# A change to a kernel

A Trainium2 kernel in Tile for eight cores. Each change is traced through the code before it is run; then its result is given, and at the end why.

## The inputs

From the reference program:

~~~python
kernel_name = 'mk_seq_postln_d1_jaxref_r8_e239b9'
~~~

The reference program's inputs, by name, type and shape, before any split over the cores:

~~~text
L0_attn_x: bfloat16 [4, 1024, 128]
L0_attn_W_attn: bfloat16 [384, 128]
L0_attn_b_attn: bfloat16 [384]
L0_attn_W_proj: bfloat16 [128, 128]
L0_attn_b_proj: bfloat16 [128]
L0_ffn_Wr: bfloat16 [128, 8]
L0_ffn_br: bfloat16 [8]
L0_ffn_W1: bfloat16 [8, 128, 512]
L0_ffn_b1: bfloat16 [8, 512]
L0_ffn_W2: bfloat16 [8, 512, 128]
L0_ffn_b2: bfloat16 [8, 128]
~~~

## The kernel

This version passes the check below.

~~~python
import math
from contextlib import ExitStack
import ml_dtypes
import numpy as np
import concourse.bass as bass
import concourse.tile as tile
from concourse import mybir
from concourse.kernels.custom_comms.operand import get_peer_info
from concourse.libnrt import ArmIdentity
F32 = mybir.dt.float32
BF16 = mybir.dt.bfloat16
ALU = mybir.AluOpType
ACTF = mybir.ActivationFunctionType
ENG = mybir.EngineType
PSUM = bass.MemoryType.PSUM
T, C, NH, HD, E, H = 1024, 128, 16, 8, 8, 512
NM = 4
NKB = 8
def input_shard_spec():
    return {"L0_attn_x": (("core_a", "core_b"), None, None)}
def _tables():
    theta = 1.0 / 10000.0 ** (2.0 * np.arange(HD // 2, dtype=np.float32) / HD)
    seq = np.arange(1, T + 1, dtype=np.float32)
    ang = np.einsum("n,d->nd", seq, theta).astype(np.float32)
    ang = np.concatenate([ang, ang], axis=-1)
    f = (np.cos(ang) + np.sin(ang)).astype(np.float32)
    fk = np.tile(f.T, (NH, 1))
    k = np.arange(128)[:, None]
    i = np.arange(64)[None, :]
    tri = np.stack([(2 * i + j >= k) for j in range(2)]).astype(np.float32)
    rmask = np.zeros((128, 4), np.float32)
    for p in range(128):
        rmask[p, (p // HD) % 4] = 1.0
    qpos = np.stack([2 * k + j + 256 * np.arange(NM)[None, :] for j in range(2)]).astype(np.float32)
    return np.ascontiguousarray(fk), tri, rmask, np.eye(128, dtype=np.float32), qpos
def phys_of_rank(arm, r):
    base = arm.logical - arm.logical % 8
    for k in range(128):
        a = ArmIdentity(k, n=128)
        if a.logical == base + r:
            return a.pa
    raise AssertionError
ORDER = (0, 3, 2, 1)
F = ORDER[0]
REST = ((2, 2), (4, 4)) if F == 0 else ((0, 4), (4, 2))
SENDS = (ORDER[:2], ORDER[2:3], ORDER[3:])
LIMIT = 70.0 ** 2 * HD
class Task:
    def __init__(self, eng, dur, fn, deps, prio, acq, rel, ready):
        self.eng, self.dur, self.fn, self.prio, self.acq, self.rel, self.ready = eng, dur, fn, prio, acq, rel, ready
        self.deps = [d for d in deps if d is not None]
        self.start = self.end = self.tok = self.alt = None
        self.whole = self.any = False
class Sched:
    WIN = 0.12
    YS = ("y0", "y1", "y2", "y3", "y4")
    def __init__(self, tokens, free):
        self.tokens = {k: [0.0] * n for k, n in tokens.items()}
        self.free = dict(free)
        self.tasks = []
        self.last = self.gate = None
        self.now = 0.0
    def add(self, eng, dur, fn, deps=(), prio=50.0, acq=(), rel=None, ready=0.0):
        t = Task(eng, dur, fn, deps, prio, acq, rel, ready)
        self.tasks.append(t)
        return t
    def slot(self, t, at=0.0):
        c = []
        for i, k in enumerate(t.acq):
            lo = at
            if k[0] == "y":
                if self.gate.start is None:
                    continue
                lo = max(at, self.gate.end + 0.22)
            if self.tokens[k]:
                c.append((max(min(self.tokens[k]), lo), i, k))
        return min(c) if c else None
    def est(self, t):
        e = max(self.free[t.eng], t.ready)
        if t.whole and len(self.tokens["h"]) < 2:
            return None
        for d in t.deps:
            if d.start is None:
                return None
            e = max(e, d.end + (0.13 if d.eng == t.eng == "DVE" else 0.0 if d.eng == t.eng else 0.3 if d.eng == "Pool" else 0.22))
        if t.acq:
            best = self.slot(t)
            if best is None:
                return None
            e = max(e, best[0])
        return e
    def run(self):
        left = list(self.tasks)
        self.tasks = []
        while left:
            by = {}
            for t in left:
                if t.alt and (t.any or self.gate.start is not None):
                    t.eng, t.dur = min(t.alt, key=lambda a: (self.free[a[0]] if self.free[a[0]] > self.now else self.now) + a[1])
                e = self.est(t)
                if e is not None:
                    by.setdefault(t.eng, []).append((e, t))
            assert by, "no task can run"
            pick = None
            for c in by.values():
                lo = min(e for e, _ in c)
                e, t = min(((e, t) for e, t in c if e <= lo + self.WIN), key=lambda x: (x[1].prio, x[0]))
                if pick is None or e < pick[0]:
                    pick = (e, t)
            e, t = pick
            self.now = max(self.now, e)
            left.remove(t)
            t.start = e
            if t.acq:
                k = self.slot(t, e)[2]
                self.tokens[k].remove(min(self.tokens[k]))
                t.tok = k
            r = t.fn(t)
            t.end = e + (r if isinstance(r, float) else t.dur)
            self.free[t.eng] = t.end
            if t.whole:
                for k in ("PE", "ACT", "DVE", "Pool"):
                    self.free[k] = max(self.free[k], t.end)
            if t.rel is not None:
                self.tokens[t.rel.tok].append(t.end + 0.22)
def kernel(tc, ins, outs):
    nc = tc.nc
    x_in = ins["L0_attn_x"][0]
    out = outs[0]
    fk_np, tri_np, rmask_np, id_np, qpos_np = _tables()
    fk_d = nc.inline_tensor(fk_np, name="fk_tab")
    tri_d = nc.inline_tensor(tri_np.astype(ml_dtypes.bfloat16), name="tri_tab")
    rmask_d = nc.inline_tensor(rmask_np, name="rmask_tab")
    id_d = nc.inline_tensor(id_np, name="id_tab")
    qpos_d = nc.inline_tensor(qpos_np, name="qpos_tab")
    jv = nc.sync.snap(nc.sync.partition_id() & 1)
    with ExitStack() as ctx:
        P = lambda name, bufs=1, **kw: ctx.enter_context(tc.tile_pool(name=name, bufs=bufs, **kw))
        cst = P("cst")
        wk = P("wk", 8)
        pp = P("pp", 18)
        hbp = P("hbp", 4)
        sl = P("sl", 1)
        ps_a = P("ps_a", 1, space=PSUM)
        ps_h = P("ps_h", 2, space=PSUM)
        s_ctx = ctx.enter_context(ExitStack())
        ps_2 = s_ctx.enter_context(tc.tile_pool(name="ps_2", bufs=2, space=PSUM))
        ps_1 = s_ctx.enter_context(tc.tile_pool(name="ps_1", bufs=1, space=PSUM))
        C1 = lambda shape, dt, name: cst.tile(shape, dt, name=name)
        xk = C1([128, NKB, C], BF16, "xk")
        wa = C1([128, 3, C], BF16, "wa")
        xq = C1([128, NM, C], BF16, "xq")
        idf = C1([128, 128], F32, "idf")
        fk = C1([128, T], F32, "fk")
        tri = C1([128, 64], BF16, "tri")
        ba = C1([128, 3], BF16, "ba")
        rmask = C1([128, 4], F32, "rmask")
        bv = C1([128, C], BF16, "bv")
        bp = C1([128, C], BF16, "bp")
        wp = C1([128, C], BF16, "wp")
        wr = C1([128, E], BF16, "wr")
        wr0 = C1([128, E], BF16, "wr0")
        w1 = C1([128, E, H], BF16, "w1")
        w1r = C1([128, E, H], BF16, "w1r")
        w2 = C1([128, E, 4, C], BF16, "w2")
        b2p = C1([128, C], BF16, "b2p")
        xv = x_in.rearrange("(m p two) c -> two p m c", two=2, p=128)
        f0, r0, r1 = 256 * F, 128 * REST[0][0], 128 * (REST[1][0] + REST[1][1])
        nc.sync.dma_start(out=xk[:, 2 * F:2 * F + 2, :], in_=x_in[f0:f0 + 256, :].rearrange("(k p) c -> p k c", p=128))
        nc.scalar.dma_start(out=wa[:], in_=ins["L0_attn_W_attn"].rearrange("(s o) c -> o s c", s=3))
        nc.sync.dma_start(out=fk[:, f0:f0 + 256], in_=fk_d[:, f0:f0 + 256])
        nc.sync.dma_start(out=tri[:], in_=tri_d[bass.ds(jv, 1)].squeeze(0))
        nc.sync.dma_start(out=xk[:, r0 // 128:r1 // 128, :], in_=x_in[r0:r1, :].rearrange("(k p) c -> p k c", p=128))
        nc.sync.dma_start(out=fk[:, r0:r1], in_=fk_d[:, r0:r1])
        nc.sync.dma_start(out=xq[:], in_=xv[bass.ds(jv, 1)].squeeze(0))
        nc.sync.dma_start(out=wp[:], in_=ins["L0_attn_W_proj"][:, :])
        nc.sync.dma_start(out=idf[:], in_=id_d[:, :])
        nc.sync.dma_start(out=w1[0:127], in_=ins["L0_ffn_W1"][:, 0:127, :].rearrange("e d h -> d e h"))
        nc.sync.dma_start(out=w1r[:], in_=ins["L0_ffn_W1"][:, 127, :].partition_broadcast(128))
        nc.sync.dma_start(out=w1[127:128, :, :], in_=ins["L0_ffn_b1"].rearrange("e (o h) -> o e h", o=1))
        nc.sync.dma_start(out=w2[:], in_=ins["L0_ffn_W2"].rearrange("e (p c) d -> p e c d", c=4))
        qpos = C1([128, NM], F32, "qpos")
        nc.sync.dma_start(out=qpos[:], in_=qpos_d[bass.ds(jv, 1)].squeeze(0))
        idb = C1([128, 128], BF16, "idb")
        zz = C1([128, 512], BF16, "zz")
        kTg = C1([128, 4, T], BF16, "kTg")
        vx = C1([128, NKB, NH, HD + 1], BF16, "vx")
        pd = [C1([128, NH, 128], BF16, f"pd{i}") for i in range(2)]
        xTb = [C1([128, C], BF16, f"xTb{m}") for m in range(NM)]
        gT = [C1([128, 128], BF16, f"gT{m}") for m in range(NM)]
        x1T = [C1([128, C], F32, f"x1T{m}") for m in range(NM)]
        mhalf = C1([128, 1], F32, "mhalf")
        eps = C1([128, 1], F32, "eps")
        hm = C1([128, NH], BF16, "hm")
        hone = C1([NH, 1], F32, "hone")
        land = [C1([128, 8, C], BF16, f"land{m}") for m in range(NM)]
        nc.vector.memset(zz[:], 0.0)
        for g in range(4):
            nc.vector.memset(kTg[:, g, f0:f0 + 256], 0.0)
        nc.vector.memset(pd[0][:], 0.0)
        nc.vector.memset(vx[:, 2 * F:2 * F + 2], 1.0)
        nc.gpsimd.memset(idb[:], 1.0)
        nc.gpsimd.memset(hm[:], 1.0)
        nc.gpsimd.memset(hone[:], 1.0)
        nc.gpsimd.affine_select(idb[:], idb[:], [[-1, 128]], ALU.is_equal, 0.0, base=0, channel_multiplier=1)
        with nc.allow_non_contiguous_dma("small bias columns"):
            nc.gpsimd.dma_start(out=ba[:], in_=ins["L0_attn_b_attn"].rearrange("(s o) -> o s", s=3))
        nc.gpsimd.dma_start(out=rmask[:], in_=rmask_d[:, :])
        nc.gpsimd.affine_select(hm[:], hm[:], [[-HD, NH]], ALU.is_ge, 0.0, base=0, channel_multiplier=1)
        nc.gpsimd.affine_select(hm[:], hm[:], [[HD, NH]], ALU.is_ge, 0.0, base=HD - 1, channel_multiplier=-1)
        nc.gpsimd.dma_start(out=bv[:], in_=ins["L0_attn_b_attn"][256:384].partition_broadcast(128))
        nc.gpsimd.dma_start(out=bp[:], in_=ins["L0_attn_b_proj"][:].partition_broadcast(128))
        nc.gpsimd.dma_start(out=wr[0:127], in_=ins["L0_ffn_Wr"][0:127, :])
        nc.gpsimd.dma_start(out=wr0[:], in_=ins["L0_ffn_Wr"][127, :].partition_broadcast(128))
        nc.gpsimd.dma_start(out=wr[127:128], in_=ins["L0_ffn_br"][:].rearrange("(o e) -> o e", o=1))
        nc.scalar.activation(pd[1][:].rearrange("p h q -> p (h q)").rearrange("p (a b) -> p a b", b=512),
                             zz[:].unsqueeze(1).to_broadcast([128, 4, 512]), ACTF.Copy)
        for b0, bn in REST:
            for g in range(4):
                nc.gpsimd.memset(kTg[:, g, 128 * b0:128 * (b0 + bn)], 0.0)
            nc.gpsimd.memset(vx[:, b0:b0 + bn], 1.0)
        nc.gpsimd.memset(b2p[:], 0.0)
        nc.gpsimd.dma_start(out=b2p[0:8, :], in_=ins["L0_ffn_b2"][:, :])
        for t in gT:
            nc.gpsimd.memset(t[:], 0.0)
        for t in xTb + x1T:
            nc.gpsimd.memset(t[96:128], 1.0)
        nc.gpsimd.memset(mhalf[:], -0.5)
        nc.gpsimd.memset(eps[:], 1e-5)
        baf = C1([128, 3], F32, "baf")
        wrf = C1([128, E], F32, "wrf")
        wT = C1([128, 3, C], BF16, "wT")
        wpT = C1([128, C], BF16, "wpT")
        xkT = C1([128, T], BF16, "xkT")
        kT = C1([128, T], BF16, "kT")
        qT = C1([128, 512], BF16, "qT")
        qm = C1([128, NM, 4, 128], BF16, "qm")
        xr = C1([128, NM, C], F32, "xr")
        nc.gpsimd.tensor_tensor(xr[:], xq[:], bp[:].unsqueeze(1).to_broadcast([128, NM, C]), op=ALU.add)
        nc.gpsimd.tensor_copy(wrf[:], wr[:])
        nc.gpsimd.tensor_tensor(wrf[0:127], wr[0:127], wr0[0:127], op=ALU.subtract)
        for t in land:
            nc.gpsimd.memset(t[:], 0.0)
        scale = 1.0 / math.sqrt(HD)
        warm = []
        def warm_up(n, w=512):
            if not warm:
                warm.append(ps_1.tile([128, 512], F32, name="warm", tag="s"))
            for _ in range(n):
                nc.tensor.matmul(warm[0][:, 0:w], zz[:, 0:128], zz[:, 0:w], start=True, stop=True)
        sc = Sched({"h": 2, "s2": 2, "s1": 1, "acc": 1, **{k: 1 for k in Sched.YS}},
                   {"PE": 3.3, "ACT": 3.9, "DVE": 3.0, "Pool": 17.0, "none": 0.0})
        psum = {"h": ps_h, "s2": ps_2, "s1": ps_1, "acc": ps_a}
        add = sc.add
        HY = ("h",) + Sched.YS
        XA, XB = 3.3, 6.0
        def ptile(t, shape, dt, name):
            if t.tok[0] == "y":
                if not psum.get("y"):
                    s_ctx.close()
                    psum["y"] = P("ps_y", 1, space=PSUM)
                t.tile = psum["y"].tile(shape, dt, name=name, tag=t.tok)
                return t.tile
            tag = {"h": "h", "acc": "acc"}.get(t.tok, "s")
            t.tile = psum[t.tok].tile(shape, dt, name=name, tag=tag)
            return t.tile
        def wt_fn(t):
            pt = ptile(t, [128, 3, C], BF16, "pt")
            for k in range(3):
                nc.tensor.transpose(pt[:, k, :], wa[:, k, :], idb[:])
        t_baf = add("DVE", 0.1, lambda t: nc.vector.tensor_copy(baf[:], ba[:]) and None, prio=0, ready=4.0)
        t_wt = add("PE", 0.3, wt_fn, prio=0, acq=("h",), ready=3.4)
        t_w = add("ACT", 0.37, lambda t: nc.scalar.copy(wT[:], t_wt.tile[:]) and None, [t_wt], 0, rel=t_wt)
        t_x, t_k, t_g, t_v, t_q = {}, {}, {}, {}, {}
        for n, ready in ((2, 3.7), (1, 5.2), (1, 6.4)):
            add("PE", 0.33 * n, lambda t, n=n: warm_up(n, 384), [t_wt], 15, ready=ready)
        def keys_T(k0, n, ready, prio):
            def fn(t):
                px = ptile(t, [128, 512], BF16, "px")
                for q in range(n):
                    nc.tensor.transpose(px[:, q * 128:(q + 1) * 128], xk[:, k0 + q, :], idb[:])
            a = add("PE", 0.07 * n, fn, prio=prio, acq=("h",), ready=ready)
            b = add("DVE", 0.07 * n + 0.07, lambda t: nc.vector.tensor_copy(
                xkT[:, k0 * 128:(k0 + n) * 128], a.tile[:, 0:n * 128]) and None, [a], prio, rel=a)
            for q in range(n):
                t_x[k0 + q] = b
        def keys_K(k0, n, prio, ready=0.0):
            w, sl = n * 128, slice(k0 * 128, (k0 + n) * 128)
            def fn(t):
                pk = ptile(t, [128, 512], F32, "pk")
                nc.tensor.matmul(pk[:, 0:w], wT[:, 1, :], xkT[:, sl], start=True, stop=True)
            a = add("PE", 0.066 * n, fn, [t_w] + [t_x[k0 + q] for q in range(n)], prio, acq=("h",))
            b = add("DVE", 0.13 * n + 0.13, lambda t: nc.vector.scalar_tensor_tensor(
                kT[:, sl], a.tile[:, 0:w], baf[:, 1:2], fk[:, sl], op0=ALU.add, op1=ALU.mult) and None,
                [a, t_baf], prio, rel=a, ready=ready)
            def gfn(t, g0):
                for g in (g0, g0 + 1):
                    r = slice(32 * g, 32 * g + 32)
                    nc.vector.tensor_copy(kTg[r, g, sl], kT[r, sl])
            c = [add("DVE", 0.065 * n + 0.14, lambda t, g0=g0: gfn(t, g0), [b], prio + 0.1 * g0) for g0 in (0, 2)]
            for q in range(n):
                t_k[k0 + q], t_g[k0 + q] = b, c
        def keys_V(k0, n, prio):
            def fn(t):
                pv = ptile(t, [128, 4, C], F32, "pv")
                for q in range(n):
                    nc.tensor.matmul(pv[:, q, :], xkT[:, (k0 + q) * 128:(k0 + q + 1) * 128], wT[:, 2, :], start=True, stop=True)
            a = add("PE", 0.068 * n, fn, [t_w] + [t_x[k0 + q] for q in range(n)], prio, acq=("h",))
            b = add("DVE", 0.14 * n + 0.07, lambda t: nc.vector.tensor_tensor(
                vx[:, k0:k0 + n, :, 0:HD],
                a.tile[:, 0:n].rearrange("p k (h d) -> p k h d", h=NH),
                bv[:].rearrange("p (h d) -> p h d", h=NH).unsqueeze(1).to_broadcast([128, n, NH, HD]),
                op=ALU.add) and None, [a], prio, rel=a, ready=5.0)
            for q in range(n):
                t_v[k0 + q] = b
        def queries(m, prio, act=False):
            def fn(t):
                pq = ptile(t, [128, 128], F32, "pq")
                nc.tensor.matmul(pq[:], wT[:, 0, :], xkT[:, bass.ds(jpe + 256 * m, 128, 2)], start=True, stop=True)
            sl = slice(128 * m, 128 * m + 128)
            a = add("PE", 0.07, fn, [t_w, t_x[2 * m], t_x[2 * m + 1]], prio, acq=("h",))
            b = add("DVE", 0.26, lambda t: nc.vector.scalar_tensor_tensor(
                qT[:, sl], a.tile[:], baf[:, 0:1], fk[:, bass.ds(jdv + 256 * m, 128, 2)],
                op0=ALU.add, op1=ALU.mult) and None, [a, t_baf], prio, rel=a)
            def mfn(t, rs):
                for r in rs:
                    if t.eng == "ACT":
                        nc.scalar.activation(qm[:, m, r, :], qT[:, sl], ACTF.Copy, scale=rmask[:, r:r + 1])
                    else:
                        nc.vector.tensor_scalar(qm[:, m, r, :], qT[:, sl], rmask[:, r:r + 1], None, op0=ALU.mult)
            if act:
                t_q[m] = [add("ACT", 0.87, lambda t: mfn(t, (0, 1, 2)), [b], prio), add("DVE", 0.17, lambda t: mfn(t, (3,)), [b], 1.15)]
            else:
                t_q[m] = [add("DVE", 0.65, lambda t: mfn(t, range(4)), [b], prio)]
        keys_T(2 * F, 2, XA, 0)
        queries(F, 0, act=True)
        keys_K(2 * F, 2, 1)
        keys_V(2 * F, 2, 6)
        if F == 0:
            keys_T(4, 4, XB, 2)
            queries(3, 3)
            keys_T(2, 2, XB, 4)
            keys_K(2, 2, 5, ready=7.5)
            keys_V(2, 2, 6.5)
            keys_K(4, 4, 7, ready=7.5)
            keys_V(4, 4, 8)
        else:
            keys_T(0, 4, XB, 2)
            keys_K(0, 4, 3, ready=7.5)
            keys_V(0, 4, 6.5)
            keys_T(4, 2, XB, 7)
            keys_K(4, 2, 7.5)
            keys_V(4, 2, 8)
        for i, m in enumerate(ORDER[1:]):
            if m not in t_q:
                queries(m, 12 + i)
        def wp_fn(t):
            nc.tensor.transpose(ptile(t, [128, C], BF16, "ptp")[:], wp[:], idb[:])
        a = add("PE", 0.07, wp_fn, prio=9, acq=("h",), ready=9.0)
        t_wp = add("DVE", 0.13, lambda t, a=a: nc.vector.tensor_copy(wpT[:], a.tile[:]) and None, [a], 9, rel=a)
        t_w1 = [add("DVE", 0.34, lambda t, e=e: (nc.vector if t.eng == "DVE" else nc.gpsimd).tensor_tensor(
            w1[0:127, e, :], w1[0:127, e, :], w1r[0:127, e, :], op=ALU.subtract) and None, prio=34, ready=17.0)
            for e in range(E)]
        for t in t_w1:
            t.alt, t.any = (("DVE", 0.34), ("Pool", 1.15)), True
        items = []
        for n, m in enumerate(ORDER):
            kbs = [0, 1, 2, 3, 6, 7, 4, 5] if n == 1 and m == 3 else [2 * m, 2 * m + 1] + list(range(2 * m))
            for kb in kbs:
                items += [(n, m, kb, g) for g in ((0, 2) if kb == 2 * m + 1 else range(4))]
        bursts, i = [], 0
        while i < len(items):
            k = (2, 2, 1)[len(bursts) % 3]
            bursts.append(items[i:i + k])
            i += k
        is_half = lambda it: it[2] == 2 * it[1] + 1
        def runs(burst):
            r, k = [], 0
            key = lambda it: (it[0], is_half(it))
            while k < len(burst):
                l = k
                while l < len(burst) and key(burst[l]) == key(burst[k]):
                    l += 1
                r.append((k, l))
                k = l
            return r
        accs, nleft, t_av = {}, {m: 0 for m in ORDER}, {m: [] for m in ORDER}
        prev_s, prev_e, half_av = None, None, {}
        live_s, live_p, live_y = [], [], []
        for i, burst in enumerate(bursts):
            def s_fn(t, burst=burst):
                s = ptile(t, [128, 2 if t.tok == "s2" else 1, 512], F32, "s")
                live_s.append(s)
                for k, (n, m, kb, g) in enumerate(burst):
                    ks = slice(kb * 128, (kb + 1) * 128)
                    if is_half(burst[k]):
                        for gi in range(2):
                            nc.tensor.matmul(s[:, k, 256 * gi:256 * gi + 256].rearrange("p (r q) -> p r q", r=4),
                                             kTg[:, g + gi, ks], qm[:, m, :, 64:128], start=True, stop=True)
                    else:
                        nc.tensor.matmul(s[:, k, :].rearrange("p (r q) -> p r q", r=4), kTg[:, g, ks], qm[:, m, :, :],
                                         start=True, stop=True)
            deps = [prev_s] + [d for it in burst for d in t_g[it[2]][it[3] // 2:(it[3] + is_half(it)) // 2 + 1]] + [d for it in burst for d in t_q[it[1]]]
            ts = prev_s = add("PE", 0.265 * len(burst), s_fn, deps, 20 + i * 0.01, acq=("s1" if i % 3 == 2 else "s2",))
            rr = runs(burst)
            ph = {}
            for ri, (k0, k1) in enumerate(rr):
                n, m, kb, g0 = burst[k0]
                half, nk = is_half(burst[k0]), k1 - k0
                lastrun = ri == len(rr) - 1
                if half:
                    o = pd[n % 2][:, 4 * g0:4 * g0 + 8 * nk, 64:128]
                    def e_fn(t, o=o, ts=ts, k0=k0, k1=k1, lastrun=lastrun):
                        if lastrun:
                            live_s.remove(ts.tile)
                        nc.scalar.activation(o, ts.tile[:, k0:k1, :].rearrange("p k (h q) -> p (k h) q", q=64), ACTF.Exp, scale=scale)
                    te = add("ACT", 0.427 * nk + 0.05, e_fn, [ts, prev_e] + half_av.get((n - 2), []), 20 + i * 0.01, rel=ts if lastrun else None)
                    prev_e = te
                    tm = add("DVE", 0.27 * nk + 0.07, lambda t, o=o, nk=nk: (nc.vector if t.eng == "DVE" else nc.gpsimd).tensor_tensor(
                        o, o, tri[:].unsqueeze(1).to_broadcast([128, 8 * nk, 64]), op=ALU.mult) and None, [te], 4.5 if n == 0 else 18)
                    tm.alt, tm.any = (("DVE", 0.27 * nk + 0.07), ("Pool", 1.02 * nk + 0.09)), True
                    tms = [tm]
                else:
                    def e_fn(t, ts=ts, k0=k0, k1=k1, ph=ph, lastrun=lastrun):
                        if lastrun:
                            live_s.remove(ts.tile)
                        live_p.append((ph, k0, k1))
                        if "p" not in ph:
                            ph["p"] = pp.tile([128, 8, 128], BF16, name="p")
                        nc.scalar.activation(ph["p"][:, 4 * k0:4 * k1, :], ts.tile[:, k0:k1, :].rearrange("p k (r q) -> p (k r) q", r=4),
                                             ACTF.Exp, scale=scale)
                    te = add("ACT", 0.427 * nk + 0.05, e_fn, [ts, prev_e], 20 + i * 0.01, rel=ts if lastrun else None)
                    prev_e = te
                    dk = [k for k in range(k0, k1) if burst[k][2] == 2 * m]
                    tms = [te]
                    if dk:
                        def m_fn(t, ph=ph, dk=dk):
                            o = ph["p"][:, 4 * dk[0]:4 * dk[-1] + 4, 0:64]
                            (nc.vector if t.eng == "DVE" else nc.gpsimd).tensor_tensor(
                                o, o, tri[:].unsqueeze(1).to_broadcast([128, 4 * len(dk), 64]), op=ALU.mult)
                        tms = [add("DVE", 0.135 * len(dk) + 0.09, m_fn, [te], 4.5 if n == 0 else 18)]
                        tms[0].alt, tms[0].any = (("DVE", 0.135 * len(dk) + 0.09), ("Pool", 0.51 * len(dk) + 0.09)), True
                nleft[m] += 1
                def av_fn(t, burst=burst, k0=k0, k1=k1, ph=ph, n=n, m=m, half=half):
                    first = m not in accs
                    if first:
                        accs[m] = ps_a.tile([128, NH, HD + 1], F32, name="acc", tag="acc")
                    nleft[m] -= 1
                    if not half:
                        live_p.remove((ph, k0, k1))
                    for k in range(k0, k1):
                        kb, g = burst[k][2], burst[k][3]
                        for hh in range(8 if half else 4):
                            h = 4 * g + hh
                            nc.tensor.matmul(accs[m][:, h, :], pd[n % 2][:, h, :] if half else ph["p"][:, 4 * k + hh, :], vx[:, kb, h, :],
                                             start=(first and k == k0 and hh == 0), stop=nleft[m] == 0, skip_group_check=True)
                ta = add("PE", 0.025 * nk * (8 if half else 4), av_fn,
                         tms + [t_v[burst[k][2]] for k in range(k0, k1)] + t_av[m][:1], 25 + i * 0.01,
                         acq=() if t_av[m] else ("acc",))
                t_av[m].append(ta)
                if half:
                    half_av.setdefault(n, []).append(ta)
        W = lambda shape, dt, name: wk.tile(shape, dt, name=name)
        gd = {}
        def sq_task(name, src, n):
            gd[name] = C1([128, n], BF16, name)
            return add("DVE", n * 0.00055 + 0.07, lambda t: nc.vector.tensor_tensor(gd[name][:], src[:], src[:], op=ALU.mult) and None,
                       list(t_k.values()) if n == T else sum(t_q.values(), []), 2.5)
        def max_task(name, c, o, nb, dep):
            def n_fn(t):
                nc.tensor.matmul(ptile(t, [NH, 512], F32, "nr")[:], hm[:], gd[name][:, 512 * c:512 * c + 512], start=True, stop=True)
            a = add("PE", 0.3, n_fn, [dep], 2.5, acq=("h",))
            return add("DVE", 0.6, lambda t: nc.vector.tensor_reduce(
                o, a.tile[:].rearrange("p (b n) -> p b n", b=nb), mybir.AxisListType.X, ALU.max) and None, [a], 2.5, rel=a)
        kn = C1([NH, NKB], F32, "kn")
        qn = C1([NH, NKB], F32, "qn")
        gfl = C1([1, 1], F32, "gfl")
        tk, tq = sq_task("ksq", kT, T), sq_task("qsq", qT, 512)
        gm = [max_task("ksq", 0, kn[:, 0:4], 4, tk), max_task("ksq", 1, kn[:, 4:8], 4, tk), max_task("qsq", 0, qn[:], 8, tq)]
        def pr_fn(t):
            kc, pr = W([NH, NKB], F32, "kc"), W([NH, NKB], F32, "pr")
            nc.vector.tensor_tensor_scan(kc[:], kn[:], kn[:], 0.0, ALU.max, ALU.max)
            nc.vector.tensor_tensor(pr[:], kc[:], qn[:], op=ALU.mult)
            gd["f"] = W([NH, 1], F32, "gf")
            nc.vector.tensor_scalar(pr[:], pr[:], LIMIT, None, op0=ALU.is_gt, op1=ALU.add, accum_out=gd["f"][:])
        def bd_fn(t):
            nc.tensor.matmul(ptile(t, [1, 1], F32, "bd")[:], gd["f"][:], hone[:], start=True, stop=True)
        a = add("DVE", 0.4, pr_fn, gm, 2.5)
        t_bd = add("PE", 0.1, bd_fn, [a], 2.5, acq=("h",))
        t_fl = add("DVE", 0.1, lambda t: nc.vector.tensor_copy(gfl[:], t_bd.tile[:]) and None, [t_bd], 2.5, rel=t_bd)
        def slow_attention():
            S1 = lambda shape, dt, name: sl.tile(shape, dt, name=name)
            kidx = S1([128, T], F32, "kidx")
            nc.gpsimd.iota(kidx[:], [[1, T]], base=0, channel_multiplier=0, allow_small_or_imprecise_dtypes=True)
            ys = S1([128, NM, NH, HD], BF16, "ys")
            with tc.For_i(0, NH, 1) as h:
                for m in range(NM):
                    n = 2 * m + 2
                    w = n * 128
                    qh = S1([128, 128], BF16, "qh")
                    nc.vector.tensor_scalar(qh[:], qT[:, 128 * m:128 * m + 128], hm[:, bass.ds(h, 1)], None, op0=ALU.mult)
                    s = S1([128, T], F32, "ss")
                    nc.vector.tensor_scalar(s[:, 0:w], kidx[:, 0:w], qpos[:, m:m + 1], -1e38, op0=ALU.is_gt, op1=ALU.mult)
                    for c in range(0, w, 512):
                        cw = min(512, w - c)
                        sp = ps_h.tile([128, 512], F32, name="sp", tag="h")
                        nc.tensor.matmul(sp[:, 0:cw], qh[:], kT[:, c:c + cw], start=True, stop=True)
                        nc.vector.tensor_tensor(s[:, c:c + cw], s[:, c:c + cw], sp[:, 0:cw], op=ALU.add)
                    nb = S1([128, 1], F32, "nb")
                    nc.vector.tensor_reduce(nb[:], s[:, 0:w], mybir.AxisListType.X, ALU.max)
                    nc.vector.tensor_scalar(nb[:], nb[:], -scale, None, op0=ALU.mult)
                    pe = S1([128, T], BF16, "pe")
                    den = S1([128, 1], F32, "den")
                    nc.scalar.activation(pe[:, 0:w], s[:, 0:w], ACTF.Exp, bias=nb[:], scale=scale, accum_out=den[:])
                    tp = ps_h.tile([128, NKB, 128], BF16, name="tp", tag="h")
                    for k in range(n):
                        nc.tensor.transpose(tp[:, k, :], pe[:, 128 * k:128 * k + 128], idb[:])
                    pT = S1([128, NKB, 128], BF16, "pT")
                    nc.vector.tensor_copy(pT[:, 0:n], tp[:, 0:n])
                    ya = ps_h.tile([128, 1, HD], F32, name="ya", tag="h")
                    for k in range(n):
                        nc.tensor.matmul(ya[:, 0, :], pT[:, k, :], vx[:, k, bass.ds(h, 1), 0:HD].squeeze(1), start=k == 0, stop=k == n - 1)
                    nc.vector.reciprocal(den[:], den[:])
                    nc.vector.tensor_scalar(ys[:, m, bass.ds(h, 1), :], ya[:], den[:], None, op0=ALU.mult)
            for m in range(NM):
                yt = ps_h.tile([128, 128], BF16, name="yt", tag="h")
                nc.tensor.transpose(yt[:], ys[:, m].rearrange("p h d -> p (h d)"), idb[:])
                yS = S1([128, 128], BF16, "yS")
                nc.vector.tensor_copy(yS[:], yt[:])
                zs = ps_h.tile([128, C], F32, name="zs", tag="h")
                nc.tensor.matmul(zs[:], yS[:], wpT[:], start=True, stop=True)
                nc.vector.tensor_tensor(xr[:, m, :], xr[:, m, :], zs[:], op=ALU.add)
            nc.vector.memset(vx[:, :, :, 0:HD], 0.0)
            nc.vector.memset(qm[:], 0.0)
            for t in pd:
                nc.vector.memset(t[:, :, 64:128], 0.0)
            for s in live_s:
                nc.vector.memset(s[:], 0.0)
            for ph, k0, k1 in live_p:
                nc.vector.memset(ph["p"][:, 4 * k0:4 * k1, :], 0.0)
            done = [m for m, _ in live_y]
            for m, acc in accs.items():
                if m not in done:
                    nc.vector.memset(acc[:, :, 0:HD], 0.0)
                    nc.vector.memset(acc[:, :, HD:HD + 1], 1.0)
            for _, y in live_y:
                nc.vector.memset(y[:], 0.0)
        def guard_fn(t):
            flag = nc.values_load(gfl[:].bitcast(mybir.dt.int32))
            with tc.If(flag != 0, preferred_fallthrough_block=False):
                slow_attention()
        t_guard = add("PE", 0.9, guard_fn, [t_fl, t_wp] + list(t_v.values()), 2.5, ready=16.0)
        t_guard.whole = True
        s_last = prev_s
        exs = []
        t_fin = {}
        def post(n, m):
            d = {}
            cp = 10 + n * 0.1 if n < NM - 1 else 9.0
            final, late = n == NM - 1, n >= NM - 2
            def y_fn(t):
                rec = W([128, NH, 1], F32, "rec")
                nc.vector.reciprocal(rec[:], accs[m][:, :, HD:HD + 1])
                d["y"] = W([128, NH, HD], BF16, "y")
                live_y.append((m, d["y"]))
                nc.vector.tensor_tensor(d["y"][:], accs[m][:, :, 0:HD], rec[:].to_broadcast([128, NH, HD]), op=ALU.mult)
            ty = add("DVE", 0.5, y_fn, t_av[m], cp, rel=t_av[m][0])
            if not final:
                t_av[ORDER[n + 1]][0].deps.append(ty)
            def yp_fn(t):
                nc.tensor.transpose(ptile(t, [128, 128], BF16, "yp")[:], d["y"][:].rearrange("p h d -> p (h d)"), idb[:])
            a = add("PE", 0.07, yp_fn, [ty, t_guard], cp, acq=("h",))
            def yT_fn(t, a=a):
                d["yT"] = W([128, 128], BF16, "yT")
                nc.vector.tensor_copy(d["yT"][:], a.tile[:])
            b = add("DVE", 0.13, yT_fn, [a], cp, rel=a)
            def zp_fn(t):
                nc.tensor.matmul(ptile(t, [128, C], F32, "zp")[:], d["yT"][:], wpT[:], start=True, stop=True)
            a = add("PE", 0.07, zp_fn, [b, t_wp], cp, acq=HY)
            def z_fn(t, a=a):
                d["z"] = W([128, C], F32, "z")
                nc.vector.tensor_tensor(d["z"][:], a.tile[:], xr[:, m, :], op=ALU.add)
            b = add("DVE", 0.2, z_fn, [a], cp, rel=a)
            def st_fn(key, zk):
                def fn(t):
                    st = W([128, 6], F32, "st")
                    nc.vector.bn_stats(st[:], d[zk][:])
                    d["mv" + key] = W([128, 2], F32, "mv")
                    nc.vector.bn_aggr(d["mv" + key][:], st[:])
                    if key == "1" or not late:
                        d["ve"] = W([128, 1], F32, "ve")
                        nc.vector.tensor_scalar(d["ve"][:], d["mv" + key][:, 1:2], 1e-5, None, op0=ALU.add)
                return fn
            def pow_fn(t):
                d["rs"] = W([128, 1], F32, "rs")
                nc.gpsimd.tensor_tensor(d["rs"][:], d["ve"][:], mhalf[:], op=ALU.pow)
            b = add("DVE", 0.6, st_fn("1", "z"), [b], cp)
            b = add("Pool", 0.51, pow_fn, [b], cp)
            def x1_fn(t):
                d["x1"] = W([128, C], F32, "x1")
                nc.vector.tensor_scalar(d["x1"][:], d["z"][:], d["mv1"][:, 0:1], d["rs"][:], op0=ALU.subtract, op1=ALU.mult)
            tx1 = add("DVE", 0.26, x1_fn, [b], cp)
            def xp_fn(t):
                nc.tensor.transpose(ptile(t, [128, C], F32, "xp")[:], d["x1"][:], idf[:])
            a = add("PE", 0.14, xp_fn, [tx1], cp, acq=HY)
            cpy = lambda t, o, i: (nc.scalar.copy if t.eng == "ACT" else nc.vector.tensor_copy)(o, i) and None
            txT = add("DVE", 0.2, lambda t, a=a: cpy(t, xTb[m][0:127], a.tile[0:127]), [a], cp)
            b = add("DVE", 0.2, lambda t, a=a: cpy(t, x1T[m][0:127], a.tile[0:127]), [a, txT], cp + 0.02, rel=a)
            txT.alt = b.alt = (("DVE", 0.2), ("ACT", 0.19))
            def lp_fn(t):
                nc.tensor.matmul(ptile(t, [128, E], F32, "lp")[:], x1T[m][:], wrf[:], start=True, stop=True)
            a = add("PE", 0.15, lp_fn, [b], cp, acq=HY)
            def mx_fn(t, a=a):
                d["lg"] = W([128, E], F32, "lg")
                nc.vector.tensor_copy(d["lg"][:], a.tile[:])
                d["top"] = W([128, 8], F32, "top")
                nc.vector.max(d["top"][:], d["lg"][:])
                d["nm"] = W([128, 1], F32, "nm")
                nc.vector.tensor_scalar(d["nm"][:], d["top"][:, 0:1], -1.0, None, op0=ALU.mult)
            b = add("DVE", 0.48, mx_fn, [a], cp, rel=a)
            def ex_fn(t, a=a):
                d["ex"] = W([128, E], F32, "ex")
                nc.scalar.activation(d["ex"][:], d["lg"][:], ACTF.Exp, bias=d["nm"][:])
            b = add("ACT", 0.15, ex_fn, [b], cp)
            exs.append(b)
            def em_fn(t, a=a):
                em, sm = W([128, E], F32, "em"), W([128, 1], F32, "sm")
                nc.vector.scalar_tensor_tensor(em[:], d["lg"][:], d["top"][:, 1:2], d["ex"][:], op0=ALU.is_ge, op1=ALU.mult, accum_out=sm[:])
                nc.vector.reciprocal(sm[:], sm[:])
                d["g"] = W([128, E], F32, "g")
                nc.vector.tensor_scalar(d["g"][:], em[:], sm[:], None, op0=ALU.mult)
            tg = add("DVE", 0.4, em_fn, [b], cp + 0.02)
            def gt_fn(t):
                nc.tensor.transpose(ptile(t, [8, 128], F32, "gtp")[:], d["g"][:], idf[:])
            ag = add("PE", 0.14, gt_fn, [tg], 23, acq=HY)
            tgt = add("DVE", 0.2, lambda t: cpy(t, gT[m][0:8, :], ag.tile[:]), [ag], 17, rel=ag)
            tgt.alt = (("DVE", 0.2), ("ACT", 0.19))
            def b2_fn(t):
                nc.tensor.matmul(ptile(t, [128, C], F32, "b2g")[:], gT[m][:], b2p[:], start=True, stop=True)
            ab = add("PE", 0.07, b2_fn, [tgt], 23, acq=HY)
            def xb_fn(t):
                d["xb"] = W([128, C], F32, "xb")
                nc.vector.tensor_tensor(d["xb"][:], ab.tile[:], d["x1"][:], op=ALU.add)
            tg = add("DVE", 0.2, xb_fn, [ab], 16, rel=ab)
            trel = []
            for e in range(E):
                def hid_fn(t, e=e):
                    if "hbs" not in d:
                        d["hbs"] = hbp.tile([128, E, 4, 128], BF16, name="hbs")
                    hp = ptile(t, [128, 4, 128], F32, "hp")
                    for c in range(4):
                        nc.tensor.matmul(hp[:, c, :], w1[:, e, :].rearrange("p (q c) -> p c q", c=4)[:, c, :], xTb[m][:], start=True, stop=True)
                a = add("PE", 0.27, hid_fn, [txT, t_w1[e]], 40 + n, acq=HY)
                def relu_fn(t, a=a, e=e):
                    if t.eng == "ACT":
                        nc.scalar.activation(d["hbs"][:, e], a.tile[:], ACTF.Relu)
                    else:
                        nc.vector.tensor_scalar(d["hbs"][:, e], a.tile[:], 0.0, None, op0=ALU.max)
                b = add("DVE", 0.6, relu_fn, [a], 35 + n, rel=a)
                b.alt = (("DVE", 0.6), ("ACT", 0.48))
                trel.append(b)
            b = tg
            for es in ((0, 1, 2), (3, 4, 5), (6, 7)) if final else ((0, 1, 2, 3), (4, 5, 6, 7)):
                tmo = prev = None
                for e in es:
                    def out_fn(t, e=e, es=es):
                        if e == es[0]:
                            d["mo"] = {**d.get("mo", {}), es[0]: ptile(t, [128, 4, C], F32, "mo")}
                        mo = d["mo"][es[0]][:, e - es[0], :]
                        for c in range(4):
                            nc.tensor.matmul(mo, d["hbs"][:, e, c, :], w2[:, e, c, :], start=c == 0, stop=c == 3)
                    prev = add("PE", 0.27, out_fn, [trel[k] for k in es] + [prev], 24 + n * 0.1, acq=() if tmo else HY, ready=19.5)
                    tmo = tmo or prev
                for e in es:
                    def acc_fn(t, e=e, es=es):
                        if e == 0:
                            d["z2"] = W([128, C], F32, "z2")
                        nc.vector.scalar_tensor_tensor(d["z2"][:], d["mo"][es[0]][:, e - es[0], :], d["g"][:, e:e + 1],
                                                       d["z2" if e else "xb"][:], op0=ALU.mult, op1=ALU.add)
                    b = add("DVE", 0.26, acc_fn, [b, prev], 9.5 if final else 16, rel=tmo if e == es[-1] else None)
            b = add("DVE", 0.5 if late else 0.6, st_fn("2", "z2"), [b], 9)
            if not late:
                b = add("Pool", 0.51, pow_fn, [b], 9.5)
            else:
                def sd_fn(t):
                    d["sd"] = W([128, 1], F32, "sd")
                    nc.scalar.activation(d["sd"][:], d["mv2"][:, 1:2], ACTF.Sqrt, bias=eps[:])
                b = add("ACT", 0.2, sd_fn, [b, sq[0]], 9)
                def rc_fn(t):
                    d["rs"] = W([128, 1], F32, "rs")
                    nc.vector.reciprocal(d["rs"][:], d["sd"][:])
                b = add("DVE", 0.07, rc_fn, [b], 9)
            t_fin[m] = add("DVE", 0.26, lambda t: nc.vector.tensor_scalar(
                land[m][:, 0, :], d["z2"][:], d["mv2"][:, 0:1], d["rs"][:], op0=ALU.subtract, op1=ALU.mult) and None, [b], 9)
        def sq_fn(t):
            sd0 = W([128, 1], F32, "sd0")
            nc.scalar.activation(sd0[:], eps[:], ACTF.Sqrt)
        sq = [add("ACT", 1.4, sq_fn, prio=37.5)]
        for n, m in enumerate(ORDER):
            post(n, m)
        sq[0].deps = list(exs)
        sc.last, sc.gate = s_last, prev_e
        coll = tc.collective(replica_groups=[list(range(8))], shared_outs=[t[:, 1:8, :] for t in land], sems=len(SENDS))
        ov = out.rearrange("b (m p j) c -> m p b (j c)", m=NM, j=2)
        with coll as cc:
            with tc.manual_schedule(engines={ENG.PE, ENG.Activation, ENG.DVE, ENG.Pool}):
                jpe = nc.tensor.snap(nc.tensor.partition_id() & 1)
                jdv = nc.vector.snap(nc.vector.partition_id() & 1)
                warm_up(4)
                sc.run()
                print("predicted", {k: round(v + 8.6, 1) for k, v in sc.free.items()}, "last exp", prev_e.end + 8.6)
            for recv, ms in zip(cc.sems, SENDS):
                for arm in tc.SwitchCoreId([ENG.Pool], n=128):
                    r = arm.logical % 8
                    tgt = phys_of_rank(arm, 0)
                    if r:
                        info = get_peer_info(arm.pa, tgt)
                        for m in ms:
                            cc.remote_dma(land[m][:, r, :], land[m][:, 0, :], remote_sem=recv,
                                          pid=info.peer_pid, routing_id=info.peer_routing_id,
                                          dma_engine_mask=info.peer_dma_mask)
                    else:
                        if ms is SENDS[0]:
                            cc.wait_entry_barrier(synchronizes=[t[:, 1:8, :] for t in land])
                        tot = sum(bin(get_peer_info(phys_of_rank(arm, s), arm.pa).peer_dma_mask).count("1") for s in range(1, 8))
                        cc.wait_inc(recv, tot * len(ms), acquire=[land[m][:, 1:8, :] for m in ms])
                for m in ms:
                    nc.sync.dma_start(out=ov[m], in_=land[m][:].rearrange("p (b j) c -> p b (j c)", j=2))
~~~

## The check

Each version is built for the chip and then run in the instruction-level simulator with its race detector on. The run must end, and the outputs must be finite and agree with the reference within bounds. A version can fail by a data race, a semaphore race, a deadlock, NaN or inf, wrong values, a read of memory that it has not written, or a refusal by the build. The simulator fills memory that was never written with NaN and refuses most reads of bytes that still belong to an earlier tile. Tile gives a tile its slot at its first write; tiles of one tag take their slots in the order in which the code first writes them, while other ready work may be reordered; a deadlock over slots is found when the kernel is built.

## Change 1, to the kernel above

~~~diff
--- before.py
+++ after.py
@@ -273,7 +273,7 @@
         t_w = add("ACT", 0.37, lambda t: nc.scalar.copy(wT[:], t_wt.tile[:]) and None, [t_wt], 0, rel=t_wt)
         t_x, t_k, t_g, t_v, t_q = {}, {}, {}, {}, {}
         for n, ready in ((2, 3.7), (1, 5.2), (1, 6.4)):
-            add("PE", 0.33 * n, lambda t, n=n: warm_up(n, 384), [t_wt], 15, ready=ready)
+            add("PE", 0.33 * n, lambda t, n=n: warm_up(n, 384), [t_wt], 22, ready=ready)
         def keys_T(k0, n, ready, prio):
             def fn(t):
                 px = ptile(t, [128, 512], BF16, "px")
~~~

### Trace

1. The diff has one hunk. In the loop `for n, ready in ((2, 3.7), (1, 5.2), (1, 6.4))` the priority of the warm-up tasks goes from 15 to 22. Those tasks call `warm_up(n, 384)`, which writes `warm[0]`, a [128, 512] F32 tile of `ps_1` with tag "s". Shapes, operands and semaphores stay. Only the task order on PE can move.

2. Who else uses that slot? `ps_1` has `bufs=1`. `ptile` maps token "s1" to `ps_1` with `tag = "s"`, so every third score burst (`"s1" if i % 3 == 2`) takes the same single slot. `warm[0]` is created once, and `warm_up(4)` before `sc.run()` writes it first, so it holds the slot. `Sched` knows nothing of this: "s1" begins with one free token at time 0, and warm tasks have no `acq`. Only emission order keeps all warm matmuls ahead of burst 2.

3. Does priority 22 move a warm task past burst 2 (priority 20.02)? PE starts at 3.3. `keys_T(0, 2)` runs 3.30–3.44 and `wt_fn` 3.44–3.74. Warm 1 is at 3.74 with no rival: the queries need `t_w`, on ACT 3.96–4.33, hence 4.55. Warm 1 runs 3.74–4.40.

4. Queries(0) runs 4.55–4.62 and keys_K 4.62–4.75. On DVE, the query write runs 4.84–5.10, the `kT` write 5.10–5.49, mask row 3 5.49–5.66, and the `gfn` pair 5.66–5.93 and 5.93–6.20. ACT masks rows 0–2 from 5.32 to 6.19.

5. Warm 2 is ready at 5.2. keys_V can start at 5.32, when an "h" token returns. Whichever falls inside the 0.12 window first, both are done by about 5.8, before `keys_T(4, 4)` at 6.00–6.28. Warm 2 therefore stays early.

6. Warm 3 has e = 6.40. Burst 0 (kb 0, g 0 and 1) needs `t_q[0]`: 6.19 + 0.22 = 6.41; its `gfn` dependency gives 6.15. The window reaches 6.52, so both are candidates, and `key=lambda x: (x[1].prio, x[0])` chooses. Old priority 15 beat 20.00; new 22 loses. Burst 0 is emitted at 6.41–6.94.

7. Could warm 3 still come before burst 2? At 6.94 burst 1 (kb 0, g 2 and 3) needs the second `gfn`: 6.42. It holds the other "s2" token and has e = 6.94, priority 20.01. Warm 3 also has e = 6.94 and loses. Burst 1 ends at 7.47. Burst 2 is kb 1, g 0, a half block: its `t_g[1]` is the same list, its `prev_s` adds no same-engine delay, and the "s1" token is free, so e equals PE free. Priority 20.02 beats 22. Key and query tasks that slip between have still lower priority numbers and only shift all candidates together. Warm 3 is emitted after burst 2.

8. What does that order mean for the slot? Burst 2 creates a `ps_1` tile with tag "s", and its first matmul needs the only slot. That slot is freed by the release of `warm[0]`, which depends on every access to that tile, warm 3's matmul included. `tc.manual_schedule` names PE, so PE keeps emission order; the Trainium skill says matmuls start and complete in program order. Burst 2 waits for a release that waits for a matmul behind burst 2 on the same queue. That is a cycle.

9. Could the order be rescued by reordering? Tiles of one tag are first written in code order, and `warm[0]` was first written long before. Both instructions sit on PE under the manual schedule, so neither moves. The remaining suspicion, a silent overwrite of scores in the shared bank, would require the slot to be handed over before warm 3's access; the release over all accessors excludes that.

10. Other places: the matmul operands `zz` and the warm bank are unchanged and legal, and no space grows. Later bursts never get to matter. The forecast is a slot deadlock on `ps_1` tag "s", found when the kernel is built, and certain because the task order is computed deterministically. The 0.01 gap between 6.40 and 6.41 does not decide it, as the window leaves another 0.11 for burst 0.

Verdict before the run: it deadlocks (chance of passing: 4 in 100).

### Result

The version deadlocked.

~~~text
concourse.bass_interp.DeadlockException: Deadlock detected!
Tile s_315 (needed by I-316, InstMatmult from kernel.py::398) is waiting for a slot of tag 's' (without tag= or offset=, a tile's tag is its name) of pool 'ps_1' (bufs=1); all of that tag's slots are held by warm_258.
If the tiles on a line above must be live at the same time, raise bufs= for their tag or give some of them another tag.
Core 0, ins I-317, InstMatmult from kernel.py::398 deadlocked waiting for instruction I-316, InstMatmult from kernel.py::398 to start in instruction I-317
Core 0, ins I-325, InstMatmult from kernel.py::291 deadlocked waiting for instruction I-317, InstMatmult from kernel.py::398 to start in instruction I-325
Core 0, ins I-327, InstMatmult from kernel.py::307 deadlocked waiting for instruction I-325, InstMatmult from kernel.py::291 to start in instruction I-327
Core 0, ins I-328, InstMatmult from kernel.py::307 deadlocked waiting for instruction I-327, InstMatmult from kernel.py::307 to start in instruction I-328
Core 0, ins I-328, InstMatmult from kernel.py::307 deadlocked waiting for instruction I-325, InstMatmult from kernel.py::291 to start in instruction I-328
Core 0, ins I-329, InstMatmult from kernel.py::250 deadlocked waiting for instruction I-328, InstMatmult from kernel.py::307 to start in instruction I-329
Core 0, ins I-332, InstMatmult from kernel.py::398 deadlocked waiting for instruction I-329, InstMatmult from kernel.py::250 to start in instruction I-332
Core 0, ins I-333, InstMatmult from kernel.py::398 deadlocked waiting for instruction I-332, InstMatmult from kernel.py::398 to start in instruction I-333
Core 0, ins I-334, InstMatmult from kernel.py::401 deadlocked waiting for instruction I-333, InstMatmult from kernel.py::398 to start in instruction I-334
Core 0, ins I-334, InstMatmult from kernel.py::401 deadlocked waiting for instruction I-332, InstMatmult from kernels/tile_own_d
~~~

## Trying a fix

Steps 7 and 8 found this: the message shows `s_315`, needed by matmul I-316, waiting for the single slot of `ps_1` tag "s" held by `warm_258`. Burst 2 must depend on all warm-up tasks, as `Sched` has no token for `warm[0]`; priority 22 can stay.

~~~diff
--- before.py
+++ after.py
@@ -273,6 +273,7 @@
         t_w = add("ACT", 0.37, lambda t: nc.scalar.copy(wT[:], t_wt.tile[:]) and None, [t_wt], 0, rel=t_wt)
         t_x, t_k, t_g, t_v, t_q = {}, {}, {}, {}, {}
+        t_warm = []
         for n, ready in ((2, 3.7), (1, 5.2), (1, 6.4)):
-            add("PE", 0.33 * n, lambda t, n=n: warm_up(n, 384), [t_wt], 22, ready=ready)
+            t_warm.append(add("PE", 0.33 * n, lambda t, n=n: warm_up(n, 384), [t_wt], 22, ready=ready))
         def keys_T(k0, n, ready, prio):
             def fn(t):
@@ -401,5 +402,5 @@
                         nc.tensor.matmul(s[:, k, :].rearrange("p (r q) -> p r q", r=4), kTg[:, g, ks], qm[:, m, :, :],
                                          start=True, stop=True)
-            deps = [prev_s] + [d for it in burst for d in t_g[it[2]][it[3] // 2:(it[3] + is_half(it)) // 2 + 1]] + [d for it in burst for d in t_q[it[1]]]
+            deps = [prev_s] + (t_warm if i == 2 else []) + [d for it in burst for d in t_g[it[2]][it[3] // 2:(it[3] + is_half(it)) // 2 + 1]] + [d for it in burst for d in t_q[it[1]]]
             ts = prev_s = add("PE", 0.265 * len(burst), s_fn, deps, 20 + i * 0.01, acq=("s1" if i % 3 == 2 else "s2",))
             rr = runs(burst)
~~~

`est` returns None for burst 2 until every warm-up task has started, and later bursts follow through `prev_s`. All accesses to the warm tile then precede the first "s1" tile on PE, so its slot can be released. Warm tasks depend only on `t_wt`, so no cycle arises. No tile or byte is added. The remaining risk is that the moved warm matmul shifts later task order onto some other slot with no token; the shift is small. Chance of passing: 92 in 100.

The patched version passed the check.

The run confirms that the patched version passes the whole check; it was not run on a chip. The patch cures the fault: priority 22 stays, and the warm matmuls may still fall behind bursts 0 and 1. It gives up their freedom to slide behind burst 2. "Burst 2 must depend on all warm-up tasks" is too strong: a tag of `warm[0]`'s own, given PSUM room, would also end the cycle. Which of the three dependencies were needed was not tested.

## Why change 1 failed

The rule is in the code: a tag with `bufs=1` gives the next tile its slot only after the release of the earlier one, and that release depends on all its accessors. PE keeps emission order under `tc.manual_schedule`. Before the change no dependency and no token kept the warm matmuls on the right side of the first "s1" burst; only the warm tasks' early `ready` times and their priority of 15, ahead of bursts that start at 20, did.

On a chip. The build stops while the instructions are being ordered, so no program exists and nothing reaches a chip.

The trace in hindsight. Step 8 decided it, and it holds. The message settles the slot, its holder and the waiting tile; which warm task was late is not printed.

Step 7 is false where it says "Burst 1 ends at 7.47". The DVE write of keys_V (6.20–6.55) returns an "h" token at 6.77, so at 6.94 `keys_T(2, 2)`, priority 4, goes first (6.94–7.08), then `queries(3)`, priority 3 (7.12–7.19), and burst 1 runs 7.19–7.72. Burst 2 is still chosen at 7.72, ahead of warm 3, as the step's remark on key and query tasks that slip between allows, so the forecast stands. The times in steps 4 to 7 are a hand simulation that the message does not print.

Step 1 is too narrow where it says "Only the task order on PE can move". Start times on PE feed the tasks of ACT, DVE and Pool through `est`, so the order there, and the engine picked from `alt`, can move too. The forecast does not rest on that sentence.

To carry over. When a priority changes in a hand-written scheduler, check whether any task uses a pool slot that the scheduler's tokens do not count. If so, and the tag has a single slot (`bufs=1`), confirm that something firmer than the old priority, such as a dependency or a counted token, keeps all its accesses ahead of the next tile of that tag on the same in-order engine, or raise `bufs=` or give it a tag of its own where there is room.
